# A change to a kernel

A Trainium2 kernel in raw Bass. Each change is traced through the code before it is run; then its result is given, and at the end why.

## The kernel

This version passes the check below. Parts that the changes do not touch are left out, as marked.

~~~python
from contextlib import ExitStack
import concourse.bass as bass
from concourse import mybir
ALU = mybir.AluOpType
ACT = mybir.ActivationFunctionType
AX = mybir.AxisListType
F32 = mybir.dt.float32
BF16 = mybir.dt.bfloat16
P = 128
LN_EPS = 1e-5
MASKED = -1e30
SLOTS = 8
MAX_ROW = 48
NPOS = 11
MAX_UNITS = 11
EXP_UNITS = 10
MAX_LEAD = 6
FIRST_AT = [(2, 2), (2, 7), (2, 9), (3, 0)]
RELU_AT = [(2, 3), (2, 8), (2, 10), (3, 0)]
SECOND_AT = [(2, 6), (2, 10), (3, 1), (3, 3)]
HIDDEN_AT = [(2, 7), (3, 0), (3, 2), (3, 4)]
DOWN_AT = [(3, 5), (3, 6), (3, 7), (3, 8)]
SETUP_IDENT = 3
SETUP = 9
def max_at(n, g, p):
    if p < MAX_UNITS - MAX_LEAD:
        return n + 1, (g + 1) % 4, p + MAX_LEAD
    return n + 2, (g + 2) % 4, p - (MAX_UNITS - MAX_LEAD)
def max_place(k):
    if k == 0:
        return 0, 0, 4, P
    if k < 3:
        return 1, 2 * (k - 1), 2, 2 * P
    if k < 7:
        return 2, k - 3, 1, 3 * P
    return 3, k - 7, 1, 4 * P
def exp_place(k):
    if k < 4:
        return [(k, 0, 0)]
    if k < 8:
        return [(k - 4, 1, 0), (k - 4, 3, 3 * P)]
    return [(2 * (k - 8), 2, 0), (2 * (k - 8) + 1, 2, 2 * P)]
def bass_preln_attention_moe_lora(nc: bass.Bass, x, w_q, w_kv, w_big, rows, tables, y):
    B, _, T, E = x.shape
    S = T * P
    D = 8
    H = E // D
    G = 4
    HG = H // G
    HK = H + G
    QL = w_q.shape[0]
    KVL = w_kv.shape[0]
    NE = 8
    R = P // NE
    FC = 4
    QKV = (HK + G) * D
    SCALE = float(D) ** -0.5
    assert S == 512 and E == P and HG == 4 and T == 4
    with ExitStack() as ctx:
        def sb(name, shape, dt=F32):
            return ctx.enter_context(nc.sbuf_tensor(name, shape, dt))
        def sem(name):
            return ctx.enter_context(nc.semaphore(name))
# ... lines 64 to 83 left out
        ident_f = sb("ident_f", [P, P])
# ... lines 85 to 116 left out
        att_t = sb("att_t", [P, S])
        x1 = sb("x1", [P, T, E])
# ... lines 119 to 123 left out
        xn2_t = sb("xn2_t", [P, S])
        logit = sb("logit", [P, T, NE])
# ... lines 126 to 132 left out
        gate = sb("gate", [P, T])
        tie = sb("tie", [P, T, NE])
        tmax = sb("tmax", [P, T])
        hot1 = sb("hot1", [P, T, NE])
        hot2 = sb("hot2", [P, T, NE])
        hot_d = sb("hot_d", [P, T, NE])
        u1 = sb("u1", [P, T, NE, R])
        ud = sb("ud", [P, T, NE, R])
        u1_t = sb("u1_t", [P, S])
        ud_t = sb("ud_t", [P, S])
        relu1 = sb("relu1", [P, FC, S])
        hid = sb("hid", [P, FC, S])
        ffn = sb("ffn", [P, T, E])
        gated = sb("gated", [P, T, E])
        y_sb = sb("y_sb", [P, T, E])
        max_ps = ctx.enter_context(nc.psum_tensor("max_ps", [P, 2, S], F32))
        sc_ps = ctx.enter_context(nc.psum_tensor("sc_ps", [P, 2, S], F32))
        pv_ps = ctx.enter_context(nc.psum_tensor("pv_ps", [P, S], F32))
        a_ps = ctx.enter_context(nc.psum_tensor("a_ps", [P, S], F32))
        f_ps = ctx.enter_context(nc.psum_tensor("f_ps", [P, 2, S], F32))
# ... lines 153 to 166 left out
        const_done = sem("const_done")
        a_full = sem("a_full")
        f_full = [sem("f_full0"), sem("f_full1")]
        passed = sem("passed")
        x1_done = sem("x1_done")
        logit_read = sem("logit_read")
        max_full = sem("max_full")
        max_done = sem("max_done")
        sc_full = sem("sc_full")
        exp_done = sem("exp_done")
        masked = sem("masked")
        pv_full = sem("pv_full")
        o_copied = sem("o_copied")
# ... lines 180 to 202 left out
        u_done = sem("u_done")
        ut_done = sem("ut_done")
        relu_done = sem("relu_done")
        hid_done = sem("hid_done")
        ffn_done = sem("ffn_done")
# ... lines 208 to 218 left out
        HEAD_START = [(stats2, 1), (hid_done, FC), (ffn_done, 1), (y_done, 1), (y_out, 16)]
        block = ctx.enter_context(nc.Block())
        def a_jobs(first, last):
            jobs = []
            for g in range(G):
                if not (last and g >= 2):
                    jobs += [("q_t", g), ("k_t", g)]
                if g > 0 and not (last and g == 3):
                    jobs.append(("max_t", g))
                if not (first and g == 0):
                    jobs.append(("out_t", g))
                if g == 0:
                    jobs.append(("max_t", g))
            return jobs
        PRO_JOBS = [("q_t", 0), ("k_t", 0), ("q_t", 1), ("k_t", 1), ("max_t", 0)]
        def a_index(b, name, g=0):
            if isinstance(b, int) and b < 0:
                return PRO_JOBS.index((name, g))
            if isinstance(b, int) and b == B:
                return (len(PRO_JOBS) + len(a_jobs(True, False)) + (B - 2) * len(a_jobs(False, False))
                        + len(a_jobs(False, True)))
            first, last = isinstance(b, int) and b == 0, isinstance(b, int) and b == B - 1
            k = a_jobs(first, last).index((name, g))
            if first:
                return len(PRO_JOBS) + k
            return (b - 1) * len(a_jobs(False, False)) + (len(PRO_JOBS) + len(a_jobs(True, False)) + k)
        def a_previous(b, name, g=0):
            if isinstance(b, int) and b < 0:
                k = PRO_JOBS.index((name, g))
                if k == 0:
                    return qt_done, 0
                return a_reader(*PRO_JOBS[k - 1])
            if isinstance(b, int) and b == B:
                return a_reader("out_t", 4 * B - 2)
            jobs = a_jobs(isinstance(b, int) and b == 0, isinstance(b, int) and b == B - 1)
            k = jobs.index((name, g))
            if k == 0:
                return a_reader("out_t", 4 * b - 2) if not isinstance(b, int) or b else a_reader("max_t", 0)
            before, at = jobs[k - 1]
            return a_reader(before, 4 * b + at + {"q_t": 2, "k_t": 2, "out_t": -1, "max_t": 1}[before])
        def a_reader(name, group):
            return {"q_t": qt_done, "k_t": kt_done, "out_t": att_done, "max_t": maxt_done}[name], group + 1
        F_PREP = [["xn1_t", "qkv1"], ["qkv0"]]
        F_FFN = [["x1", "xn2_t", "logit", "u1_t", "c0", "c0+", "c2", "c2+"],
                 ["att_t", "u", "ud_t", "c1", "c1+", "c3", "c3+", "ffn"]]
        def f_bank(name):
            return 0 if name in F_PREP[0] + F_FFN[0] else 1
        def f_use(b, name):
            bank = f_bank(name)
            if name in F_PREP[bank]:
                ffns = 0 if isinstance(b, int) and b < 2 else b - 2
                preps, k = b, F_PREP[bank].index(name)
            else:
                ffns, k = b, F_FFN[bank].index(name)
                preps = min(b + 3, B) if isinstance(b, int) else b + 3
            return bank, len(F_FFN[bank]) * ffns + (len(F_PREP[bank]) * preps + k)
# ... lines 275 to 291 left out
        def f_reader(b, name):
            if name[0] == "c":
                if name[-1] == "+":
                    return hid_done, FC * (b + 1) + int(name[1]) + 1
                return relu_done, FC * b + int(name[1]) + 1
            return {"xn1_t": (xn1t_done, b + 1), "qkv0": (raw_done, 2 * b + 1), "qkv1": (raw_done, 2 * b + 2),
                    "att_t": (att_t_done, b + 1), "x1": (x1_done, b + 1), "xn2_t": (xn2t_done, b + 1),
                    "u": (u_done, 2 * b + 2), "logit": (logit_read, b + 1), "u1_t": (ut_done, 2 * b + 1),
                    "ud_t": (ut_done, 2 * b + 2), "ffn": (ffn_done, b + 2)}[name]
        def wait_from(eng, semaphore, value):
            if not (isinstance(value, int) and value <= 0):
                eng.wait_ge(semaphore, value)
        def wait_apart(eng, semaphore, value):
            eng.wait_ge(semaphore, value)
            if not isinstance(value, int):
                eng.sem_inc(passed, 1)
        def rotation(t0, t1):
            both = raw[:, t0:t1, 0:HK * D].rearrange("p t (h d) -> p t h d", d=D)
            a, b, cos, sin = (v[:, t0:t1] for v in (rot_a, rot_b, cos_t, sin_t))
            n, h = t1 - t0, D // 2
            return [(a, both, cos.to_broadcast([P, n, HK, D])),
                    (b[:, :, :, 0:h], both[:, :, :, h:D], sin[:, :, :, 0:h].to_broadcast([P, n, HK, h])),
                    (b[:, :, :, h:D], both[:, :, :, 0:h], sin[:, :, :, h:D].to_broadcast([P, n, HK, h]))]
        def rotation_sums(t0, t1):
            return [(rq[:, t0 * H:t1 * H, :].rearrange("p (t h) d -> p t h d", h=H),
                     rot_a[:, t0:t1, 0:H, :], rot_b[:, t0:t1, 0:H, :]),
                    (rk[:, t0 * G:t1 * G, :].rearrange("p (t h) d -> p t h d", h=G),
                     rot_a[:, t0:t1, H:HK, :], rot_b[:, t0:t1, H:HK, :])]
        @block.sync
        def _(sp):
# ... lines 322 to 325 left out
            sp.dma_start(wbig[:, :], w_big).then_inc(big_in, 16)
            sp.dma_start(row_sb[:, :], rows.to_broadcast([P, 2 * E + NE])).then_inc(big_in, 16)
            def load_x(b):
                wait_from(sp, xn1_done, b)
                sp.dma_start(x_sb[:, :, :], x[b]).then_inc(x_in, 16)
            def load_residual(b):
                wait_from(sp, bias_added, b)
                sp.dma_start(x_res[:, :, :], x[b]).then_inc(xres_in, 16)
            def max_rows(n, g):
                sp.wait_ge(maxt_done, n + 1)
                for c in range(2):
                    r = 64 * c + MAX_ROW
                    sp.dma_start(q_t[r:r + 3, g, :, :], max_t[3 * c:3 * c + 3, :, :]).then_inc(max_rows_in, 16)
            def store(b):
                sp.wait_ge(y_done, b + 2)
                sp.dma_start(y[b], y_sb[:, :, :]).then_inc(y_out, 16)
            def step(b, first=False, last=False, load=True):
                for g in range(G):
                    if g == 1:
                        load_residual(b)
                        if load:
                            load_x(b + 2)
                    if not (last and g == 3):
                        max_rows(4 * b + g + 1, (g + 1) % G)
                    if g == 3 and not first:
                        store(b - 1)
# ... lines 352 to 365 left out
            def done(ins):
                nonlocal n_setup
                ins.then_inc(setup, 1)
                n_setup += 1
# ... lines 370 to 386 left out
            def rstd(stats, n, var, ve, out, chain, k, ready):
                wait_apart(pool, stats, n)
                nc.gpsimd.tensor_scalar(ve[:, :], var[:, :, 1], LN_EPS, None, ALU.add).then_inc(chain, 1)
                pool.wait_ge(chain, k)
                nc.gpsimd.tensor_tensor(out[:, :], ve[:, :], neg_half[:, :], ALU.pow).then_inc(ready, 1)
            def rstd1_of(b):
                rstd(stats1, b + 1, mv1, ve1, rstd1, c_pool, 2 * b if not isinstance(b, int) or b else 1, rstd1_done)
            def rotate_products(b):
                pool.wait_ge(raw_done, 2 * b + 2)
                for out, in0, in1 in rotation(0, T):
                    last = nc.gpsimd.tensor_tensor(out, in0, in1, ALU.mult)
                last.then_inc(c_pool, 1)
            def rotate_sums(b):
                pool.wait_ge(c_pool, 2 * b + 1)
                pool.wait_ge(parts_done, 2 * b)
                for out, in0, in1 in rotation_sums(0, T):
                    last = nc.gpsimd.tensor_tensor(out, in0, in1, ALU.add)
                last.then_inc(rope_done, 1)
            def split_rests(b):
                pool.wait_ge(high_done, 2 * b + 1)
                nc.gpsimd.tensor_tensor(rest_q[:, :, :], rq[:, :, :], q_slots[:, :, 0, :], ALU.subtract)\
                  .then_inc(rest_done, 1)
                pool.wait_ge(high_done, 2 * b + 2)
                nc.gpsimd.tensor_tensor(rest_k[:, :, :], rk[:, :, :], k_slots[:, :, 0, 2, :], ALU.subtract)\
                  .then_inc(rest_done, 1)
            def values(b, g0, g1):
                wait_from(pool, pv_full, 4 * b + g1 - 4)
                wait_apart(pool, raw_done, 2 * b + 2)
                v = raw[:, :, HK * D:QKV].rearrange("p t (g d) -> p t g d", d=D)
                nc.gpsimd.tensor_copy(v_aug[:, :, g0:g1, 0:D], v[:, :, g0:g1, :]).then_inc(v_done, 1)
# ... lines 417 to 427 left out
            def add_out_bias(b):
                pool.wait_ge(xres_in, 16 * (b + 1))
                pool.wait_ge(big_in, 32)
                pool.wait_ge(stats2, b + 1)
                nc.gpsimd.tensor_tensor(x_bias[:, :, :], x_res[:, :, :],
                                        bout_row.rearrange("p (o d) -> p o d", o=1).to_broadcast([P, T, E]),
                                        ALU.add).then_inc(bias_added, 1)
            def rstd2_of(b):
                rstd(stats2, b + 2, mv2, ve2, rstd2, c_pool2, b + 1, rstd2_done)
            def step(b, first=False, last=False):
                for g in range(G):
                    n = 4 * b + g
                    if g == 0 and not last:
                        rstd1_of(b + 1)
                    if g == 1 and not first:
                        rstd2_of(b - 1)
                    if g == 1 and not last:
                        rotate_sums(b + 1)
                    clear_later_keys(n, g, 0)
                    if g == 0 and not first:
                        values(b, 3, 4)
                        add_out_bias(b - 1)
                    if g == 1 and not last:
                        split_rests(b + 1)
                    clear_later_keys(n, g, 1)
                    clear_later_keys(n, g, 2)
                    if g == 0 and not last:
                        rotate_products(b + 1)
                    clear_later_keys(n, g, 3)
                    if g == 3 and not last:
                        values(b + 1, 0, 3)
# ... lines 459 to 470 left out
        def _(act):
            def a_read(b, name, g=0):
                act.wait_ge(a_full, a_index(b, name, g) + 1)
            def raw_copy(b, j):
                bank, k = f_use(b, f"qkv{j}")
                act.wait_ge(f_full[bank], k + 1)
                if j == 0:
                    wait_from(act, rope_done, b)
                    wait_from(act, v_done, 2 * b)
                nc.scalar.activation(raw[:, 2 * j:2 * j + 2, :],
                                     f_ps[:, bank, 0:2 * QKV].rearrange("p (t c) -> p t c", t=2), ACT.Copy)\
                  .then_inc(raw_done, 1)
            def k_t_copy(n, step, slot, g):
                a_read(step, "k_t", slot)
                wait_from(act, sc_full, EXP_UNITS * (n - 3))
                nc.scalar.activation(k_t[0:64, g, 0, :], a_bf[0:64, 0:S], ACT.Copy)
                nc.scalar.activation(k_t[64:P, g, 1, :], a_bf[64:P, 0:S], ACT.Copy).then_inc(kt_done, 1)
            def max_t_copy(n, step, slot):
                a_read(step, "max_t", slot)
                wait_from(act, max_rows_in, 32 * n)
                nc.scalar.activation(max_t[:, :, :], a_bf[0:6, :].rearrange("p (a q) -> p a q", a=2), ACT.Copy)\
                  .then_inc(maxt_done, 1)
            def exp_unit(n, g, k):
                if k == 0:
                    wait_from(act, pv_full, n - 1)
                act.wait_ge(sc_full, EXP_UNITS * n + k + 1)
                nc.scalar.activation(probs[:, g % 2, k, :], sc_ps[:, k % 2, :], ACT.Exp, scale=SCALE)\
                  .then_inc(exp_done, 1)
            def o_copy(n):
                act.wait_ge(pv_full, n + 1)
                wait_from(act, att_done, n)
                nc.scalar.activation(o_sb[:, :], pv_ps[:, :], ACT.Copy).then_inc(o_copied, 1)
            def f_copy(b, name, out, ready):
                bank, k = f_use(b, name)
                act.wait_ge(f_full[bank], k + 1)
                nc.scalar.activation(out[:, :], f_ps[:, bank, :], ACT.Copy).then_inc(ready, 1)
            def router_exp(b):
                act.wait_ge(logit_done, b + 1)
                nc.scalar.activation(ex[:, :, :], logit[:, :, :], ACT.Exp).then_inc(ex_done, 1)
            def relu(b, c):
                bank, k = f_use(b, f"c{c}")
                act.wait_ge(f_full[bank], k + 1)
                act.wait_ge(hid_done, FC * (b + 1))
                nc.scalar.activation(relu1[:, c, :], f_ps[:, bank, :], ACT.Relu, bias=bi[:, c:c + 1])\
                  .then_inc(relu_done, 1)
            def ffn_task(b, g, p):
                if (g, p) == (1, 4):
                    f_copy(b, "xn2_t", xn2_t, xn2t_done)
                if (g, p) == (1, 7):
                    router_exp(b)
                if (g, p) == (2, 1):
                    f_copy(b, "u1_t", u1_t, ut_done)
                if (g, p) == (2, 5):
                    f_copy(b, "ud_t", ud_t, ut_done)
                if (g, p) in RELU_AT:
                    relu(b, RELU_AT.index((g, p)))
            def step(b, first=False, last=False):
                for g in range(G):
                    n = 4 * b + g
                    for p in range(NPOS):
                        if p == (7 if g or first else 8) and not (last and g == 3):
                            max_t_copy(n + 1, b, g)
                        if p < EXP_UNITS:
                            exp_unit(n, g, p)
                        if p == 2 and not (last and g >= 2):
                            k_t_copy(n + 2, b, g, (g + 2) % G)
                        if g == 0 and p == 5 and not last:
                            f_copy(b + 1, "xn1_t", xn1_t, xn1t_done)
                        if p == 4 and not (first and g == 0):
                            o_copy(n - 1)
                        if g == 0 and not last:
                            if p == 7:
                                raw_copy(b + 1, 0)
                            if p == 8:
                                raw_copy(b + 1, 1)
                        if not first:
                            ffn_task(b - 1, g, p)
            act.wait_ge(wqkv_ps, 1)
            nc.scalar.activation(wqkv[:, :], max_ps[:, 0, 0:QKV], ACT.Copy).then_inc(wqkv_done, 1)
            f_copy(0, "xn1_t", xn1_t, xn1t_done)
            raw_copy(0, 0)
# ... lines 552 to 566 left out
        def _(dve):
            def norm_stats(xs, st, mv, chain, k, ready):
                for t in range(T):
                    last = nc.vector.bn_stats(st[:, t, :], xs[:, t, :])
                last.then_inc(chain, 1)
                wait_apart(dve, chain, k)
                for t in range(T):
                    last = nc.vector.bn_aggr(mv[:, t, :], st[:, t, :])
                last.then_inc(ready, 1)
            def normalise(xs, mv, rs, out, tiles, ready):
                for t in tiles:
                    last = nc.vector.tensor_scalar(out[:, t, :], xs[:, t, :], mv[:, t, 0:1], rs[:, t:t + 1],
                                                   ALU.subtract, ALU.mult)
                if t == T - 1:
                    last.then_inc(ready, 1)
            def stats1_of(b):
                dve.wait_ge(x_in, 16 * (b + 1))
                norm_stats(x_sb, st1, mv1, c_prep, b + 1, stats1)
            def normalise1(b, half):
                dve.wait_ge(rstd1_done, b + 1)
                wait_from(dve, xn1t_done, b)
                normalise(x_sb, mv1, rstd1, xn1, range(2 * half, 2 * half + 2), xn1_done)
# ... lines 589 to 599 left out
            def high_q(b):
                dve.wait_ge(rope_done, b + 1)
                wait_from(dve, qt_done, 4 * b)
                nc.vector.tensor_copy(q_slots[:, :, 0:3, :], rq[:, :, :].rearrange("p r (o d) -> p r o d", o=1)
                                      .to_broadcast([P, T * H, 3, D])).then_inc(high_done, 1)
            def high_k(b):
                wait_from(dve, kt_done, 4 * b)
                for e in range(2):
                    last = nc.vector.tensor_copy(k_slots[:, :, e, 2:5, :], rk[:, :, :].rearrange("p r (o d) -> p r o d", o=1)
                                                 .to_broadcast([P, T * G, 3, D]))
                last.then_inc(high_done, 1)
            def rests_first():
                dve.wait_ge(high_done, 1)
                nc.vector.tensor_tensor(rest_q[:, :, :], rq[:, :, :], q_slots[:, :, 0, :], ALU.subtract).then_inc(rest_done, 1)
                dve.wait_ge(high_done, 2)
                nc.vector.tensor_tensor(rest_k[:, :, :], rk[:, :, :], k_slots[:, :, 0, 2, :], ALU.subtract).then_inc(rest_done, 1)
            def mid_q(b):
                dve.wait_ge(rest_done, 2 * b + 1)
                nc.vector.tensor_copy(q_slots[:, :, 3:6:2, :], rest_q[:, :, :].rearrange("p r (o d) -> p r o d", o=1)
                                      .to_broadcast([P, T * H, 2, D])).then_inc(mid_done, 1)
            def mid_k(b):
                dve.wait_ge(rest_done, 2 * b + 2)
                for e in range(2):
                    last = nc.vector.tensor_copy(k_slots[:, :, e, 0:6:5, :], rest_k[:, :, :].rearrange("p r (o d) -> p r o d", o=1)
                                                 .to_broadcast([P, T * G, 2, D]))
                last.then_inc(mid_done, 1)
            def low_q(b):
                dve.wait_ge(mid_done, 2 * b + 1)
                nc.vector.tensor_tensor(q_slots[:, :, 4, :], rest_q[:, :, :], q_slots[:, :, 3, :], ALU.subtract)\
                  .then_inc(parts_done, 1)
            def low_k(b):
                dve.wait_ge(mid_done, 2 * b + 2)
                for e in range(2):
                    last = nc.vector.tensor_tensor(k_slots[:, :, e, 1, :], rest_k[:, :, :], k_slots[:, :, e, 0, :], ALU.subtract)
                last.then_inc(parts_done, 1)
            def q_t_copy(n, step, slot, g):
                dve.wait_ge(a_full, a_index(step, "q_t", slot) + 1)
                wait_from(dve, sc_full, EXP_UNITS * (n - 3))
                nc.vector.tensor_copy(q_t[:, g, :, :].rearrange("p a q -> p (a q)"), a_bf[:, :])\
                  .then_inc(qt_done, 1)
            def max_unit(n, g, k):
                t, h0, nh, width = max_place(k)
                dve.wait_ge(max_full, MAX_UNITS * n + k + 1)
                if k == 0:
                    wait_from(dve, max_parts_done, n)
                src = max_ps[:, (g + k) % 2, 0:nh * width].rearrange("p (h k) -> p h k", h=nh)
                nc.vector.tensor_reduce(neg_max[:, t, h0:h0 + nh], src, AX.X, ALU.max, negate=True)\
                  .then_inc(max_done, 1)
# ... lines 648 to 669 left out
            def att_t_copy(b):
                bank, k = f_use(b, "att_t")
                dve.wait_ge(f_full[bank], k + 1)
                nc.vector.tensor_copy(att_t[:, :], f_ps[:, bank, :]).then_inc(att_t_done, 1)
            def residual(b):
                bank, k = f_use(b, "x1")
                dve.wait_ge(f_full[bank], k + 1)
                dve.wait_ge(bias_added, b + 1)
                dve.wait_ge(y_done, b + 1)
                nc.vector.tensor_tensor(x1[:, :, :], f_ps[:, bank, :].rearrange("p (t d) -> p t d", t=T),
                                        x_bias[:, :, :], ALU.add).then_inc(x1_done, 1)
            def stats2_of(b):
                dve.wait_ge(x1_done, b + 1)
                norm_stats(x1, st2, mv2, c_ffn, (ROUTER_CHAIN + 1) * b + 1, stats2)
            def normalise2(b, half):
                dve.wait_ge(rstd2_done, b + 1)
                normalise(x1, mv2, rstd2, xn2, range(2 * half, 2 * half + 2), xn2_done)
            def over(a):
                return a[:, :].rearrange("p (t o) -> p t o", o=1).to_broadcast([P, T, NE])
            ROUTER_CHAIN = 13
            def linked(b, i):
                dve.wait_ge(c_ffn, (ROUTER_CHAIN + 1) * b + (i + 1))
            def link(ins):
                ins.then_inc(c_ffn, 1)
            rank = rank_row.rearrange("p (o e) -> p o e", o=1).to_broadcast([P, T, NE])
            def router_logits(b):
                bank, k = f_use(b, "logit")
                dve.wait_ge(f_full[bank], k + 1)
                nc.vector.tensor_tensor(logit[:, :, :], f_ps[:, bank, 0:T * NE].rearrange("p (t e) -> p t e", t=T),
                                        gate_b_row.rearrange("p (o e) -> p o e", o=1).to_broadcast([P, T, NE]),
                                        ALU.add).then_inc(logit_read, 1)
                dve.wait_ge(logit_read, b + 1)
                link(nc.vector.tensor_reduce(lmax[:, :], logit[:, :, :], AX.X, ALU.max))
                linked(b, 1)
                nc.vector.tensor_tensor(logit[:, :, :], logit[:, :, :], over(lmax), ALU.subtract)\
                  .then_inc(logit_done, 1)
            def router_best(b):
                dve.wait_ge(ex_done, b + 1)
                link(nc.vector.tensor_reduce(top1[:, :], ex[:, :, :], AX.X, ALU.max))
                nc.vector.tensor_reduce(esum[:, :], ex[:, :, :], AX.X, ALU.add)
                linked(b, 2)
                link(nc.vector.tensor_tensor(tie[:, :, :], ex[:, :, :], over(top1), ALU.is_equal))
            def router_ties(b, i):
                linked(b, i)
                link(nc.vector.tensor_tensor(tie[:, :, :], tie[:, :, :], rank, ALU.mult))
                linked(b, i + 1)
                link(nc.vector.tensor_reduce(tmax[:, :], tie[:, :, :], AX.X, ALU.max))
            def router_first(b):
                linked(b, 5)
                link(nc.vector.tensor_tensor(hot1[:, :, :], tie[:, :, :], over(tmax), ALU.is_equal))
                nc.vector.reciprocal(ersum[:, :], esum[:, :])
            def router_others(b):
                linked(b, 6)
                link(nc.vector.scalar_tensor_tensor(out=ex[:, :, :], in0=hot1[:, :, :], scalar=-2.0,
                                                    in1=ex[:, :, :], op0=ALU.mult, op1=ALU.add))
                linked(b, 7)
                link(nc.vector.tensor_reduce(top2[:, :], ex[:, :, :], AX.X, ALU.max))
            def router_next(b):
                linked(b, 8)
                link(nc.vector.tensor_tensor(tie[:, :, :], ex[:, :, :], over(top2), ALU.is_equal))
                link(nc.vector.tensor_tensor(tsum[:, :], top1[:, :], top2[:, :], ALU.add))
            def router_second(b):
                linked(b, 12)
                link(nc.vector.tensor_tensor(hot2[:, :, :], tie[:, :, :], over(tmax), ALU.is_equal))
                nc.vector.tensor_tensor(gate[:, :], tsum[:, :], ersum[:, :], ALU.mult)
                linked(b, 13)
                nc.vector.tensor_tensor(hot_d[:, :, :], hot2[:, :, :], hot1[:, :, :], ALU.subtract).then_inc(hot_done, 1)
            def low_rank(b, expert):
                bank, k = f_use(b, "u")
                dve.wait_ge(f_full[bank], k + 1)
                if expert == 0:
                    linked(b, 6)
                else:
                    dve.wait_ge(hot_done, b + 1)
                out, hot = ((u1, hot1), (ud, hot_d))[expert]
                nc.vector.tensor_tensor(out[:, :, :, :], f_ps[:, bank, :].rearrange("p (t e r) -> p t e r", t=T, e=NE),
                                        hot[:, :, :].rearrange("p t (e o) -> p t e o", o=1)
                                        .to_broadcast([P, T, NE, R]), ALU.mult).then_inc(u_done, 1)
            def hidden(b, c):
                bank, k = f_use(b, f"c{c}+")
                dve.wait_ge(f_full[bank], k + 1)
                nc.vector.scalar_tensor_tensor(out=hid[:, c, :], in0=f_ps[:, bank, :], scalar=neg_bi[:, c:c + 1],
                                               in1=relu1[:, c, :], op0=ALU.max, op1=ALU.add).then_inc(hid_done, 1)
            def add_out_const(b):
                bank, k = f_use(b, "ffn")
                dve.wait_ge(f_full[bank], k + 1)
                nc.vector.tensor_tensor(ffn[:, :, :], f_ps[:, bank, :].rearrange("p (t d) -> p t d", t=T),
                                        out_const[:, :].rearrange("p (o d) -> p o d", o=1).to_broadcast([P, T, E]),
                                        ALU.add).then_inc(ffn_done, 1)
            def output(b):
                dve.wait_ge(ffn_done, b + 2)
                dve.wait_ge(y_out, 16 * (b + 1))
                for t in range(T):
                    last = nc.vector.scalar_tensor_tensor(out=y_sb[:, t, :], in0=ffn[:, t, :], scalar=gate[:, t:t + 1],
                                                          in1=x1[:, t, :], op0=ALU.mult, op1=ALU.add)
                last.then_inc(y_done, 1)
            def ffn_task(b, g, p):
                if (g, p) == (0, 8):
                    att_t_copy(b)
                if (g, p) == (0, 10):
                    residual(b)
                if (g, p) == (1, 0):
                    stats2_of(b)
                if (g, p) == (1, 2):
                    normalise2(b, 0)
                if (g, p) == (1, 3):
                    normalise2(b, 1)
                if (g, p) in ROUTER_AT:
                    task, *args = ROUTER_AT[g, p]
                    task(b, *args)
                if (g, p) in HIDDEN_AT:
                    hidden(b, HIDDEN_AT.index((g, p)))
                if (g, p) == (3, 8):
                    add_out_const(b)
                if (g, p) == (3, 9):
                    output(b)
            def step(b, first=False, last=False):
                for g in range(G):
                    n = 4 * b + g
                    for p in range(NPOS):
                        if p == 5 and not (last and g == 3):
                            split_max(n + 1)
                        if (g, p) == (0, 0) and not last:
                            stats1_of(b + 1)
                        m, place, k = max_at(n, g, p)
                        if not (last and (g == 3 or g == 2 and k < MAX_LEAD)):
                            max_unit(m, place, k)
                        if p == 0 and not (last and g >= 2):
                            q_t_copy(n + 2, b, g, (g + 2) % G)
                        if p == (9 if g else 5) and not (first and g == 0):
                            normalise_att(n - 1, b if g else b - 1, b, g, (g - 1) % G)
                        if not last and (g, p) in PREP_AT:
                            task, *args = PREP_AT[g, p]
                            task(b + 1, *args)
                        if not first:
                            ffn_task(b - 1, g, p)
            ROUTER_AT = {(1, 6): [router_logits], (1, 7): [router_best], (1, 8): [router_ties, 3], (1, 9): [router_first],
                         (1, 10): [low_rank, 0], (2, 0): [router_others], (2, 1): [router_next],
                         (2, 2): [router_ties, 10], (2, 3): [router_second], (2, 4): [low_rank, 1]}
            PREP_AT = {(0, 2): [normalise1, 0], (0, 3): [normalise1, 1], (1, 3): [high_q],
                       (1, 4): [high_k], (1, 7): [mid_q], (1, 8): [mid_k], (1, 9): [low_q], (1, 10): [low_k]}
            stats1_of(0)
            nc.vector.memset(q_parts[:, :, MAX_ROW:], 0.0)
            nc.vector.memset(k_parts[:, :, :, MAX_ROW:MAX_ROW + 3], 1.0)
            nc.vector.memset(k_parts[:, :, :, MAX_ROW + 3:], 0.0)
            normalise1(0, 0)
            normalise1(0, 1)
# ... lines 817 to 847 left out
        def _(pe):
            def a_write(step, name, g=0):
                wait_from(pe, *a_previous(step, name, g))
            def f_write(b, name):
                for semaphore, value in f_previous(b, name):
                    pe.wait_ge(semaphore, value)
                return f_bank(name)
            def project(b, j):
                bank = f_write(b, f"qkv{j}")
                pe.wait_ge(xn1t_done, b + 1)
                for i in range(2):
                    t = 2 * j + i
                    last = nc.tensor.matmul(f_ps[:, bank, i * QKV:(i + 1) * QKV], xn1_t[:, t * P:(t + 1) * P], wqkv[:, :],
                                            start=True, stop=True)
                last.then_inc(f_full[bank], 1)
            def xn1_transpose(b):
                f_transpose(b, "xn1_t", lambda t: xn1[:, t, :], xn1_done, b + 1)
# ... lines 865 to 873 left out
            def k_transpose(b, step, slot, g):
                a_write(step, "k_t", slot)
                pe.wait_ge(parts_done, 2 * b + 2)
                for t in range(T):
                    last = nc.tensor.transpose(a_bf[:, t * P:(t + 1) * P],
                                               k_parts[:, t * G + g, :, :].rearrange("p e r -> p (e r)"), ident_b[:, :])
                last.then_inc(a_full, 1)
# ... lines 881 to 893 left out
            def max_transpose(n, step, slot):
                a_write(step, "max_t", slot)
                pe.wait_ge(max_parts_done, n + 1)
                for pp in range(2):
                    for t in range(T):
                        last = nc.tensor.transpose(a_bf[0:6, pp * S + t * P:pp * S + (t + 1) * P],
                                                   max_parts[:, t, 2 * pp:2 * pp + 2, :].rearrange("p h c -> p (h c)"),
                                                   ident_b[:, :])
                last.then_inc(a_full, 1)
            def exp_unit(n, g, k):
                if k == 0:
                    pe.wait_ge(max_rows_in, 32 * (n + 1))
                wait_from(pe, exp_done, EXP_UNITS * n + k - 1)
                for h, j, col in exp_place(k):
                    last = nc.tensor.matmul(sc_ps[:, k % 2, col:col + S - j * P], k_t[:, g, h % 2, j * P:(j + 1) * P],
                                            q_t[:, g, h // 2, j * P:S], start=True, stop=True)
                last.then_inc(sc_full, 1)
            def weigh_values(n, b, g, k):
                j = (0, 1, 3, 2)[k]
                if k == 0:
                    wait_from(pe, o_copied, n)
                    pe.wait_ge(v_done, 2 * b + (2 if g == G - 1 else 1))
                pe.wait_ge(masked, 4 * n + k + 1)
                for h in range(HG):
                    unit, col = next((u, c) for u in range(EXP_UNITS) for hh, jj, c in exp_place(u) if (hh, jj) == (h, j))
# ... lines 919 to 923 left out
            def out_transpose(n, step, slot):
                a_write(step, "out_t", slot)
                pe.wait_ge(o_copied, n + 1)
                for t in range(T):
                    last = nc.tensor.transpose(a_ps[:, t * P:(t + 1) * P], o_sb[:, t * P:(t + 1) * P], ident_f[:, :])
                last.then_inc(a_full, 1)
            def f_transpose(b, name, src, ready, value):
                bank = f_write(b, name)
                pe.wait_ge(ready, value)
                for t in range(T):
                    last = nc.tensor.transpose(f_ps[:, bank, t * P:(t + 1) * P], src(t), ident_f[:, :])
                last.then_inc(f_full[bank], 1)
            def token_major(b, name, lhs, rhs, width, ready, value):
                bank = f_write(b, name)
                pe.wait_ge(ready, value)
                for t in range(T):
                    last = nc.tensor.matmul(f_ps[:, bank, t * width:(t + 1) * width], lhs[:, t * P:(t + 1) * P], rhs,
                                            start=True, stop=True)
                last.then_inc(f_full[bank], 1)
            def first_expert(b, c):
                bank = f_write(b, f"c{c}")
                nc.tensor.matmul(f_ps[:, bank, :], wi_t[:, c, :], xn2_t[:, :], start=True, stop=False, skip_group_check=True)
                pe.wait_ge(ut_done, 2 * b + 1)
                nc.tensor.matmul(f_ps[:, bank, :], lb_t[:, c, :], u1_t[:, :], start=False, stop=False,
                                 skip_group_check=True).then_inc(f_full[bank], 1)
            def second_expert(b, c):
                bank = f_write(b, f"c{c}+")
                pe.wait_ge(ut_done, 2 * b + 2)
                nc.tensor.matmul(f_ps[:, bank, :], lb_t[:, c, :], ud_t[:, :], start=False, stop=True,
                                 skip_group_check=True).then_inc(f_full[bank], 1)
            def down(b, t):
                if t == 0:
                    f_write(b, "ffn")
                    pe.wait_ge(hid_done, FC * (b + 2))
                bank, _ = f_use(b, "ffn")
                for c in range(FC):
                    last = nc.tensor.matmul(f_ps[:, bank, t * P:(t + 1) * P], hid[:, c, t * P:(t + 1) * P],
                                            wo_t[:, c, :], start=c == 0, stop=c == FC - 1)
                if t == T - 1:
                    last.then_inc(f_full[bank], 1)
            def ffn_task(b, g, p):
                if (g, p) == (0, 8):
                    f_transpose(b, "att_t", lambda t: att[:, t, :, :].rearrange("p h d -> p (h d)"), att_done, 4 * (b + 1))
                if (g, p) == (0, 9):
                    token_major(b, "x1", att_t, wout, P, att_t_done, b + 1)
                if (g, p) == (1, 4):
                    f_transpose(b, "xn2_t", lambda t: xn2[:, t, :], xn2_done, b + 1)
                if (g, p) == (1, 5):
                    token_major(b, "logit", xn2_t, gate_t, NE, xn2t_done, b + 1)
                    token_major(b, "u", xn2_t, la_t, P, xn2t_done, b + 1)
                if (g, p) == (2, 0):
                    f_transpose(b, "u1_t", lambda t: u1[:, t, :, :].rearrange("p e r -> p (e r)"), u_done, 2 * b + 1)
                if (g, p) == (2, 5):
                    f_transpose(b, "ud_t", lambda t: ud[:, t, :, :].rearrange("p e r -> p (e r)"), u_done, 2 * b + 2)
                if (g, p) in FIRST_AT:
                    first_expert(b, FIRST_AT.index((g, p)))
                if (g, p) in SECOND_AT:
                    second_expert(b, SECOND_AT.index((g, p)))
                if (g, p) in DOWN_AT:
                    down(b, DOWN_AT.index((g, p)))
            def step(b, first=False, last=False):
                for g in range(G):
                    n = 4 * b + g
                    for p in range(NPOS):
                        if p == (9 if g else 5) and not (first and g == 0):
                            out_transpose(n - 1, b, g)
                        m, place, k = max_at(n, g, p)
                        if not (last and (g == 3 or g == 2 and k < MAX_LEAD)):
                            max_unit(m, place, k)
                        if p < EXP_UNITS:
                            exp_unit(n, g, p)
                        if p < T and not (first and g == 0):
                            weigh_values(n - 1, b if g else b - 1, (g - 1) % G, p)
                        if not (last and g >= 2):
                            if p == 0:
                                q_transpose(b + (g >= 2), b, g, (g + 2) % G)
                            if p == 1:
                                k_transpose(b + (g >= 2), b, g, (g + 2) % G)
                        if p == (6 if g or first else 7) and not (last and g == 3):
                            max_transpose(n + 1, b, g)
                        if g == 0 and not last:
                            if p == 4:
                                xn1_transpose(b + 1)
                            if p == 6:
                                project(b + 1, 0)
                            if p == 7:
                                project(b + 1, 1)
                        if not first:
                            ffn_task(b - 1, g, p)
            pe.wait_ge(small_in, 32)
            nc.tensor.matmul(max_ps[:, 0, 0:P], wq_in[:, 0:P], wq_in[:, P:2 * P], start=True, stop=True)
            nc.tensor.matmul(max_ps[:, 0, P:QKV], wkv_in[:, 0:P], wkv_in[:, P:P + QKV - P], start=True, stop=True)\
              .then_inc(wqkv_ps, 1)
            pe.wait_ge(setup, SETUP_IDENT)
            xn1_transpose(0)
            pe.wait_ge(wqkv_done, 1)
            project(0, 0)
            project(0, 1)
            pe.wait_ge(big_in, 32)
            for c in range(FC):
                last = nc.tensor.matmul(max_ps[:, 1, 0:E], bi[:, c:c + 1].to_broadcast([P, P]), wo_t[:, c, :],
                                        start=c == 0, stop=c == FC - 1)
            last.then_inc(const_ps, 1)
            pe.wait_ge(setup, SETUP)
            pe.wait_ge(cleared, 1)
            q_transpose(0, -1, 0, 0)
# ... lines 1030 to 1051 left out
def kernel(**inputs):
# ... lines 1053 to 1057 left out
    B, S, E = x.shape
    T = S // P
    G, D = 4, 8
    H = E // D
    NE, R, _ = w["L0_ffn_lora_A"].shape
    F = w["L0_ffn_wi"].shape[0]
    FC = F // P
# ... lines 1065 to 1072 left out
    def by_token(a):
        return a.reshape(T, P, D).transpose(1, 0, 2).reshape(P, T * D)
    rank = np.tile(np.arange(NE, 0, -1, dtype=np.float32), (P, 1))
# ... lines 1076 to 1093 left out
    args = [nc.dram_tensor(k, v.shape, mybir.dt.from_np(v.dtype), kind="ExternalInput").ap() for k, v in arrays.items()]
    y = nc.dram_tensor("y", (B, P, T, E), F32, kind="ExternalOutput").ap()
# ... lines 1096 to 1099 left out
~~~

## The check

Each version is built for the chip and then run in the instruction-level simulator with its race detector on. The run must end, and the outputs must be finite and agree with the reference within bounds. A version can fail by a data race, a semaphore race, a deadlock, NaN or inf, wrong values, a read of memory that it has not written, or a refusal by the build. The simulator fills memory that was never written with NaN and refuses most reads of bytes that still belong to an earlier tile.

## Change 1, to the kernel above

~~~diff
--- before.py
+++ after.py
@@ -15,11 +15,12 @@
 MAX_UNITS = 11
 EXP_UNITS = 10
 MAX_LEAD = 6
-FIRST_AT = [(2, 2), (2, 7), (2, 9), (3, 0)]
-RELU_AT = [(2, 3), (2, 8), (2, 10), (3, 0)]
-SECOND_AT = [(2, 6), (2, 10), (3, 1), (3, 3)]
-HIDDEN_AT = [(2, 7), (3, 0), (3, 2), (3, 4)]
-DOWN_AT = [(3, 5), (3, 6), (3, 7), (3, 8)]
+BASE_AT = [(1, 8), (1, 9), (2, 9), (2, 10)]
+FIRST_AT = [(2, 3), (2, 4), (2, 9), (2, 10)]
+RELU_AT = [(2, 4), (2, 5), (2, 10), (3, 0)]
+SECOND_AT = [(2, 7), (2, 7), (3, 0), (3, 1)]
+HIDDEN_AT = [(2, 8), (2, 9), (3, 1), (3, 2)]
+DOWN_AT = [(3, 3), (3, 4), (3, 5), (3, 6)]
 SETUP_IDENT = 3
 SETUP = 9
 def max_at(n, g, p):
@@ -136,6 +137,7 @@
         hot1 = sb("hot1", [P, T, NE])
         hot2 = sb("hot2", [P, T, NE])
         hot_d = sb("hot_d", [P, T, NE])
+        u = sb("u", [P, S])
         u1 = sb("u1", [P, T, NE, R])
         ud = sb("ud", [P, T, NE, R])
         u1_t = sb("u1_t", [P, S])
@@ -170,6 +172,7 @@
         passed = sem("passed")
         x1_done = sem("x1_done")
         logit_read = sem("logit_read")
+        u_copied = sem("u_copied")
         max_full = sem("max_full")
         max_done = sem("max_done")
         sc_full = sem("sc_full")
@@ -223,6 +226,8 @@
             for g in range(G):
                 if not (last and g >= 2):
                     jobs += [("q_t", g), ("k_t", g)]
+                if g == 2 and not first:
+                    jobs += [("u1_t", 0), ("ud_t", 0)]
                 if g > 0 and not (last and g == 3):
                     jobs.append(("max_t", g))
                 if not (first and g == 0):
@@ -231,12 +236,12 @@
                     jobs.append(("max_t", g))
             return jobs
         PRO_JOBS = [("q_t", 0), ("k_t", 0), ("q_t", 1), ("k_t", 1), ("max_t", 0)]
+        LAST_JOBS = [("out_t", 0), ("u1_t", 0), ("ud_t", 0)]
         def a_index(b, name, g=0):
             if isinstance(b, int) and b < 0:
                 return PRO_JOBS.index((name, g))
             if isinstance(b, int) and b == B:
-                return (len(PRO_JOBS) + len(a_jobs(True, False)) + (B - 2) * len(a_jobs(False, False))
-                        + len(a_jobs(False, True)))
+                return a_index(B - 1, "out_t", 3) + 1 + LAST_JOBS.index((name, g))
             first, last = isinstance(b, int) and b == 0, isinstance(b, int) and b == B - 1
             k = a_jobs(first, last).index((name, g))
             if first:
@@ -249,18 +254,21 @@
                     return qt_done, 0
                 return a_reader(*PRO_JOBS[k - 1])
             if isinstance(b, int) and b == B:
-                return a_reader("out_t", 4 * B - 2)
+                k = LAST_JOBS.index((name, g))
+                return [a_reader("out_t", 4 * B - 2), a_reader("out_t", 4 * B - 1), (ut_done, 2 * B - 1)][k]
             jobs = a_jobs(isinstance(b, int) and b == 0, isinstance(b, int) and b == B - 1)
             k = jobs.index((name, g))
             if k == 0:
                 return a_reader("out_t", 4 * b - 2) if not isinstance(b, int) or b else a_reader("max_t", 0)
             before, at = jobs[k - 1]
+            if before in ("u1_t", "ud_t"):
+                return ut_done, 2 * b - 1 if before == "u1_t" else 2 * b
             return a_reader(before, 4 * b + at + {"q_t": 2, "k_t": 2, "out_t": -1, "max_t": 1}[before])
         def a_reader(name, group):
             return {"q_t": qt_done, "k_t": kt_done, "out_t": att_done, "max_t": maxt_done}[name], group + 1
         F_PREP = [["xn1_t", "qkv1"], ["qkv0"]]
-        F_FFN = [["x1", "xn2_t", "logit", "u1_t", "c0", "c0+", "c2", "c2+"],
-                 ["att_t", "u", "ud_t", "c1", "c1+", "c3", "c3+", "ffn"]]
+        F_FFN = [["x1", "xn2_t", "logit", "c0", "c0+", "c2", "c2+"],
+                 ["att_t", "u", "c1", "c1+", "c3", "c3+", "ffn"]]
         def f_bank(name):
             return 0 if name in F_PREP[0] + F_FFN[0] else 1
         def f_use(b, name):
@@ -296,8 +304,7 @@
                 return relu_done, FC * b + int(name[1]) + 1
             return {"xn1_t": (xn1t_done, b + 1), "qkv0": (raw_done, 2 * b + 1), "qkv1": (raw_done, 2 * b + 2),
                     "att_t": (att_t_done, b + 1), "x1": (x1_done, b + 1), "xn2_t": (xn2t_done, b + 1),
-                    "u": (u_done, 2 * b + 2), "logit": (logit_read, b + 1), "u1_t": (ut_done, 2 * b + 1),
-                    "ud_t": (ut_done, 2 * b + 2), "ffn": (ffn_done, b + 2)}[name]
+                    "u": (u_copied, b + 1), "logit": (logit_read, b + 1), "ffn": (ffn_done, b + 2)}[name]
         def wait_from(eng, semaphore, value):
             if not (isinstance(value, int) and value <= 0):
                 eng.wait_ge(semaphore, value)
@@ -504,6 +511,9 @@
                 bank, k = f_use(b, name)
                 act.wait_ge(f_full[bank], k + 1)
                 nc.scalar.activation(out[:, :], f_ps[:, bank, :], ACT.Copy).then_inc(ready, 1)
+            def a_copy(b, name, out):
+                a_read(b + 1, name)
+                nc.scalar.activation(out[:, :], a_ps[:, :], ACT.Copy).then_inc(ut_done, 1)
             def router_exp(b):
                 act.wait_ge(logit_done, b + 1)
                 nc.scalar.activation(ex[:, :, :], logit[:, :, :], ACT.Exp).then_inc(ex_done, 1)
@@ -518,10 +528,12 @@
                     f_copy(b, "xn2_t", xn2_t, xn2t_done)
                 if (g, p) == (1, 7):
                     router_exp(b)
-                if (g, p) == (2, 1):
-                    f_copy(b, "u1_t", u1_t, ut_done)
+                if (g, p) == (1, 6):
+                    f_copy(b, "u", u, u_copied)
+                if (g, p) == (2, 2):
+                    a_copy(b, "u1_t", u1_t)
                 if (g, p) == (2, 5):
-                    f_copy(b, "ud_t", ud_t, ut_done)
+                    a_copy(b, "ud_t", ud_t)
                 if (g, p) in RELU_AT:
                     relu(b, RELU_AT.index((g, p)))
             def step(b, first=False, last=False):
@@ -735,14 +747,13 @@
                 linked(b, 13)
                 nc.vector.tensor_tensor(hot_d[:, :, :], hot2[:, :, :], hot1[:, :, :], ALU.subtract).then_inc(hot_done, 1)
             def low_rank(b, expert):
-                bank, k = f_use(b, "u")
-                dve.wait_ge(f_full[bank], k + 1)
+                dve.wait_ge(u_copied, b + 1)
                 if expert == 0:
                     linked(b, 6)
                 else:
                     dve.wait_ge(hot_done, b + 1)
                 out, hot = ((u1, hot1), (ud, hot_d))[expert]
-                nc.vector.tensor_tensor(out[:, :, :, :], f_ps[:, bank, :].rearrange("p (t e r) -> p t e r", t=T, e=NE),
+                nc.vector.tensor_tensor(out[:, :, :, :], u[:, :].rearrange("p (t e r) -> p t e r", t=T, e=NE),
                                         hot[:, :, :].rearrange("p t (e o) -> p t e o", o=1)
                                         .to_broadcast([P, T, NE, R]), ALU.mult).then_inc(u_done, 1)
             def hidden(b, c):
@@ -803,11 +814,11 @@
                             task(b + 1, *args)
                         if not first:
                             ffn_task(b - 1, g, p)
-            ROUTER_AT = {(1, 6): [router_logits], (1, 7): [router_best], (1, 8): [router_ties, 3], (1, 9): [router_first],
-                         (1, 10): [low_rank, 0], (2, 0): [router_others], (2, 1): [router_next],
-                         (2, 2): [router_ties, 10], (2, 3): [router_second], (2, 4): [low_rank, 1]}
-            PREP_AT = {(0, 2): [normalise1, 0], (0, 3): [normalise1, 1], (1, 3): [high_q],
-                       (1, 4): [high_k], (1, 7): [mid_q], (1, 8): [mid_k], (1, 9): [low_q], (1, 10): [low_k]}
+            ROUTER_AT = {(1, 7): [router_logits], (1, 8): [router_best], (1, 9): [router_ties, 3], (1, 10): [router_first],
+                         (2, 0): [low_rank, 0], (2, 1): [router_others], (2, 2): [router_next],
+                         (2, 3): [router_ties, 10], (2, 4): [router_second], (2, 5): [low_rank, 1]}
+            PREP_AT = {(0, 2): [normalise1, 0], (0, 3): [normalise1, 1], (1, 4): [high_q], (1, 6): [high_k],
+                       (1, 7): [mid_q], (1, 8): [mid_k], (1, 9): [low_q], (1, 10): [low_k]}
             stats1_of(0)
             nc.vector.memset(q_parts[:, :, MAX_ROW:], 0.0)
             nc.vector.memset(k_parts[:, :, :, MAX_ROW:MAX_ROW + 3], 1.0)
@@ -940,9 +951,18 @@
                     last = nc.tensor.matmul(f_ps[:, bank, t * width:(t + 1) * width], lhs[:, t * P:(t + 1) * P], rhs,
                                             start=True, stop=True)
                 last.then_inc(f_full[bank], 1)
-            def first_expert(b, c):
+            def u_transpose(b, name, src, ready):
+                a_write(b + 1, name)
+                pe.wait_ge(u_done, ready)
+                for t in range(T):
+                    last = nc.tensor.transpose(a_ps[:, t * P:(t + 1) * P],
+                                               src[:, t, :, :].rearrange("p e r -> p (e r)"), ident_f[:, :])
+                last.then_inc(a_full, 1)
+            def base(b, c):
                 bank = f_write(b, f"c{c}")
                 nc.tensor.matmul(f_ps[:, bank, :], wi_t[:, c, :], xn2_t[:, :], start=True, stop=False, skip_group_check=True)
+            def first_expert(b, c):
+                bank = f_bank(f"c{c}")
                 pe.wait_ge(ut_done, 2 * b + 1)
                 nc.tensor.matmul(f_ps[:, bank, :], lb_t[:, c, :], u1_t[:, :], start=False, stop=False,
                                  skip_group_check=True).then_inc(f_full[bank], 1)
@@ -971,14 +991,17 @@
                 if (g, p) == (1, 5):
                     token_major(b, "logit", xn2_t, gate_t, NE, xn2t_done, b + 1)
                     token_major(b, "u", xn2_t, la_t, P, xn2t_done, b + 1)
-                if (g, p) == (2, 0):
-                    f_transpose(b, "u1_t", lambda t: u1[:, t, :, :].rearrange("p e r -> p (e r)"), u_done, 2 * b + 1)
+                if (g, p) == (2, 1):
+                    u_transpose(b, "u1_t", u1, 2 * b + 1)
                 if (g, p) == (2, 5):
-                    f_transpose(b, "ud_t", lambda t: ud[:, t, :, :].rearrange("p e r -> p (e r)"), u_done, 2 * b + 2)
-                if (g, p) in FIRST_AT:
-                    first_expert(b, FIRST_AT.index((g, p)))
-                if (g, p) in SECOND_AT:
-                    second_expert(b, SECOND_AT.index((g, p)))
+                    u_transpose(b, "ud_t", ud, 2 * b + 2)
+                for c in range(FC):
+                    if (g, p) == BASE_AT[c]:
+                        base(b, c)
+                    if (g, p) == FIRST_AT[c]:
+                        first_expert(b, c)
+                    if (g, p) == SECOND_AT[c]:
+                        second_expert(b, c)
                 if (g, p) in DOWN_AT:
                     down(b, DOWN_AT.index((g, p)))
             def step(b, first=False, last=False):
~~~

### Trace

1. The diff, in its order.
   - Position lists: new `BASE_AT`; moved `FIRST_AT`, `RELU_AT`, `SECOND_AT`, `HIDDEN_AT`, `DOWN_AT`.
   - SBUF: new `u` [128, 512] F32, 2 KiB per partition. Semaphore: new `u_copied`.
   - `a_jobs`: `("u1_t", 0), ("ud_t", 0)` inserted at g == 2, after q_t and k_t, when not first.
   - `LAST_JOBS`, `a_index`, `a_previous`: the two jobs are counted on the `a_ps` bank.
   - `F_FFN`: u1_t leaves f bank 0 and ud_t leaves f bank 1. `f_reader`: u is released by `u_copied`.
   - ACT: new `a_copy`; u copy at (1, 6), u1_t copy at (2, 2), ud_t copy at (2, 5).
   - DVE: `low_rank` reads SBUF `u`; `ROUTER_AT` one position later; high_q and high_k moved.
   - PE: `u_transpose` at (2, 1) and (2, 5) into `a_ps`; `base` split from `first_expert`.

2. Job order on the `a_ps` bank. A middle step lists, for g == 2: q_t 2, k_t 2, u1_t, ud_t, max_t 2, out_t 2. PE issues `q_transpose` at p 0 and `k_transpose` at p 1, then `ffn_task` at the end of p 1 with u1_t, ud_t at p 5, `max_transpose` at p 6 and `out_transpose` at p 9. The order agrees. In the last step, g == 2 has no q_t or k_t, and the list starts with u1_t, ud_t. The indices match too.

3. Index after the last step. `a_index(B - 1, "out_t", 3) + 1` is one past the final entry of `a_jobs(False, True)`, whose last job is out_t 3. The old sum gave the same total. The calls in the epilogue are left out (lines 1030 to 1051).

4. Release values. For ud_t, the job before is u1_t, so the wait is `ut_done` at 2*b - 1. FFN batch b-1 brings u1_t to 2(b-1)+1 = 2b-1. For max_t 2 the job before is ud_t, giving 2b. Both values are right, and the conditional binds only to the second element of the returned tuple.

5. What does u1_t wait for in a middle step? `before, at = ("k_t", 2)`, so `a_reader("k_t", 4 * b + 2 + 2)` gives `kt_done` at 4b + 5. With b = 1 this is 9. The prologue makes groups 0 and 1, and `k_t_copy(n + 2, ...)` adds one per g, so the copy at step b, g has count 4b + g + 3. At b = 1, g = 2 that is 9: the wait needs exactly this step's own copy at g = 2. `HEAD_START` has no entry for `kt_done`.

6. Where is that copy on ACT? In ACT's step, position (2, 2) first runs `if p < EXP_UNITS: exp_unit(n, g, p)` and only then `if p == 2 and not (last and g >= 2): k_t_copy(...)`. The exp unit starts with `act.wait_ge(sc_full, EXP_UNITS * n + k + 1)`. For n = 6, k = 2 the value is 63.

7. Who raises `sc_full` to 63? PE's `exp_unit(n, g, k)` adds one per unit, called with k = p. After PE's (2, 1) the count is 62. The 63rd increment belongs to the exp unit at PE (2, 2), which is behind the whole of (2, 1) in PE's program.

8. The cycle. PE at (2, 1) runs `u_transpose(b - 1, "u1_t", ...)`, whose first line `a_write(b + 1, name)` waits for `kt_done` >= 9. ACT cannot reach that increment, since it waits for `sc_full` >= 63. PE cannot issue the matmuls that give 63, since its wait is earlier in its program. TensorE's reorder window only pulls weight loads ahead, and by the Trainium skill's TensorE page matmuls start and complete in program order; a wait in the stream is not passed by later matmuls. Could an earlier increment fill the gap? `sc_full` is raised only by exp units, each with its fixed count, and ACT's waits on it use the same numbering, so none is spare. Nothing else in the printed code raises `kt_done`.

9. Was this harmless before the change? The writer after k_t 2 was max_t 2 at p 6, well after ACT's p 2 copy. The old u1_t transpose at (2, 0) wrote an f bank and had no `kt_done` wait. The cycle is therefore new.

10. Does a middle step exist? In step 0 `first` suppresses the FFN task, so no u1_t. In the last step the job before u1_t is out_t 1, giving `att_done` at 4b + 1, reached by `normalise_att` at DVE (1, 9), so that step does not close the cycle. The cycle needs a step neither first nor last. The counts `(B - 2) * len(a_jobs(False, False))`, the non-integer b handling throughout and the `passed` increments made only for non-integer values point to a loop over middle steps, hence B above 2. The value of B itself is not shown.

11. The f banks. Bank 0 on PE: xn1_t, qkv1, x1, xn2_t, logit, base c0 at (1, 8), first c0 (2, 3), second c0 (2, 7), c2 at (2, 9). Base c0 follows `logit_read` from DVE (1, 7). Bank 1: base c1 at (1, 9) follows `u_copied` from ACT (1, 6). Base c2 needs hidden c0 at DVE (2, 8), and base c3 at (2, 10) needs hidden c1 at DVE (2, 9). Forward order holds. `f_previous` is left out. The base matmul has start=True and first_expert has start=False on the same bank, with no other writer to that bank between them.

12. ACT relu c0 at (2, 4) follows first c0; relu c1 at (2, 5) comes after the ud_t copy, which needs PE (2, 5) and DVE low_rank 1 at (2, 5). PE's first c1 is at (2, 4), so no second cycle forms there. Seconds at (2, 7) find `relu_done` for both.

13. The new buffer `u`. ACT writes it after `f_full` for the u job; DVE reads after `u_copied` >= b + 1. The next write follows the next batch's u matmul, which is behind the transposes that waited on `u_done` for both low_rank calls. Operands are F32 in SBUF, legal for both engines. The 2 KiB growth is small.

14. The moved high_q at (1, 4) and high_k at (1, 6) keep `rope_done` and `high_done` waits. Pool's `split_rests` waits for `high_done` 2b + 2 during g = 1, and DVE mid_q at (1, 7) follows high_k, so it is fed. `clear_later_keys` is left out.

15. Weighing. No earlier race, bad value or refusal appears on the printed lines. The `kt_done` and `sc_full` cycle between PE (2, 1) and ACT (2, 2) does not depend on timing and is met in the first middle step. The forecast is a deadlock; the remaining doubt is the unseen B.

Verdict before the run: it deadlocks (chance of passing: 4 in 100).

### Result

The version deadlocked.

~~~text
DeadlockException: Deadlock detected!
simulate(): machine quiescent with 7 timeline(s) still parked — deadlock:
  Core 0: ACT waits for PE, PE waits for ACT.
  The program has branches, so an instruction said to be still to come may never run.
  Core 0: ACT is stuck at I-764 (Activation, kernel.py:504): sc_full (Sem121) is 62 and must be >= 63. PE I-2800 (Matmult, kernel.py:919) adds 1 on each pass of its loop, and PE is stuck in that loop at I-3280; 79 more instructions would add to it.
  Core 0: PE is stuck at I-3280 (RegisterAlu, just before kernel.py:958): kt_done (Sem136) is 8 and must be >= 9. ACT I-598 (Activation, kernel.py:494) adds 1 on each pass of its loop, and ACT is stuck in that loop at I-764; 5 more instructions would add to it.
  Core 0: DVE is stuck at I-1697 (TensorReduce, kernel.py:658): max_full (Sem119) is 85 and must be >= 86. PE I-2791 (Matmult, kernel.py:903) adds 1 on each pass of its loop, and PE is stuck in that loop at I-3280; 70 more instructions would add to it.
  Core 0: PL is stuck at I-321 (EventSemaphore, just before kernel.py:433): exp_done (Sem122) is 62 and must be >= 64. ACT I-578 (Activation, kernel.py:504) adds 1 on each pass of its loop, and ACT is stuck in that loop at I-764; 79 more instructions would add to it.
  Core 0: SP is stuck at I-94 (DMACopy, kernel.py:345): maxt_done (Sem138) is 7 and must be >= 8. ACT I-650 (Activation, kernel.py:498) adds 1 on each pass of its loop, and ACT is stuck in that loop at I-764; 6 more instructions would add to it.
~~~

## Trying a fix

Steps 5 to 8 found it: ACT I-764 lacks `sc_full` 63, which PE raises at (2, 2), while PE I-3280 before line 958 lacks `kt_done` 9. The u1_t transpose must follow that exp unit in PE's program; `a_write` must stay, since it guards `a_ps`.

~~~diff
--- before.py
+++ after.py
@@ -992,5 +992,5 @@
                     token_major(b, "logit", xn2_t, gate_t, NE, xn2t_done, b + 1)
                     token_major(b, "u", xn2_t, la_t, P, xn2t_done, b + 1)
-                if (g, p) == (2, 1):
+                if (g, p) == (2, 2):
                     u_transpose(b, "u1_t", u1, 2 * b + 1)
                 if (g, p) == (2, 5):
~~~

At (2, 2) PE issues its exp unit before the transpose, so ACT gets 63, copies k_t, then waits for u1_t in the same position. PE needs the resulting `ut_done` only at (2, 3). Job order and counts stay as they are. The ud_t handshake at (2, 5) also runs forward. The remaining risk is a fault hidden behind this one, in `f_previous` or the epilogue, both left out; the printed orders make a pass probable. Chance of passing: 87 in 100.

The patched version passed the check.

The run confirms that placing the u1_t transpose behind PE's exp unit ends the deadlock, and that no second fault stood behind it in this check; it does not cover a chip, where the patched version was not run. This cures the fault. It gives up one position of the transpose's lead over c0's `first_expert`. By the code, `k_t_copy` ahead of ACT's `exp_unit` would also break the cycle (not run), so the try's statement that the transpose must follow that exp unit is too strict: it is one way to break the cycle.

## Why change 1 failed

The deciding rule comes from the code: each engine's program meets its waits in order, so no increment can come from behind a wait that is still closed. Before the change the next `a_ps` writer after k_t 2 was `max_transpose` at p 6, after PE had issued the score unit that ACT needs first. A chip would hang too, since the Trainium skill's page on debugging hangs lists an unsatisfiable set of semaphore waits as a cause.

The trace in hindsight. Steps 5 to 8 decided it, and they hold. One side remark is false: step 14 says the moved `high_q` and `high_k` keep `rope_done` and `high_done` waits. `high_q` waits for `rope_done` and `qt_done`, and `high_k` only for `kt_done`; both raise `high_done`, and neither waits for it. That slip does not touch the cycle. Step 10 inferred a middle step without seeing B; the message settles that with its loops. Step 3 left the epilogue calls unread. Step 11 noted that `f_previous` is hidden, and step 14 the same of `clear_later_keys`; neither carries the finding. The pass of the patched version shows no fault in those hidden parts that this check finds.

To carry over. When a job is inserted into a shared PSUM bank's rotation, work out which reader its writer now waits for, then check that this reader's engine can reach the release without an increment that the waiting engine issues later.
